# A change to a kernel

A Trainium2 kernel in raw Bass. Each change is traced through the code before it is run; then its result is given, and at the end why.

## The kernel

This version passes the check below. Lines that stand in the diff are not repeated here, as marked.

~~~python
from contextlib import ExitStack
import concourse.bass as bass
import concourse.mybir as mybir
ALU = mybir.AluOpType
ACT = mybir.ActivationFunctionType
AX_X = mybir.AxisListType.X
F32 = mybir.dt.float32
F32R = mybir.dt.float32r
I32 = mybir.dt.int32
U32 = mybir.dt.uint32
P = 128
LANG_BIAS = 5.0
# ... lines 13 to 75 stand in the diff
        top_at = sb("top_at", [P, NT, 2], F32)
        margin = sb("margin", [P, NT], F32)
        e_margin = sb("e_margin", [P, NT], F32)
        half_den = sb("half_den", [P, NT], F32)
        weight = sb("weight", [P, NT, 2], F32)
        chosen = sb("chosen", [P, NT, 2, E], F32)
        chosen_w = sb("chosen_w", [P, NT, 2, E], F32)
        gates = sb("gates", [P, NT, E], F32)
        gated = sb("gated", [P, NT, ER], F32)
        z_b = sb("z_b", [P, 3, O], F32)
        square = sb("square", [P, 2, O], F32)
        norm2 = sb("norm2", [P, NT, 2], F32)
        norm = sb("norm", [P, NT, 2], F32)
# ... lines 89 to 98 stand in the diff
        p_in = sem("p_in")
        lang_in = sem("lang_in")
        hi_done = sem("hi_done")
        lo_done = sem("lo_done")
        pB_done = sem("pB_done")
# ... lines 104 to 117 stand in the diff
        gated_done = sem("gated_done")
        gt_done = sem("gt_done")
        gt_hi_done = sem("gt_hi_done")
        gt_lo_done = sem("gt_lo_done")
        u_done = sem("u_done")
        u_hi_done = sem("u_hi_done")
        u_lo_done = sem("u_lo_done")
        z_done = sem("z_done")
        m_done = sem("m_done")
        zb_done = sem("zb_done")
        z_squared = sem("z_squared")
        m_squared = sem("m_squared")
        norm_done = sem("norm_done")
        gamma_step = sem("gamma_step")
# ... lines 132 to 151 stand in the diff
            for h in range(2):
                tiles = slice(h * HT, (h + 1) * HT)
                sp.dma_start(x_out[:, tiles, :], x_rows[:, tiles, :]).then_inc(xt_in[h], 16)
            for t in range(NT):
                sp.wait_ge(out_done, t + 1)
                sp.dma_start(out[t * P:(t + 1) * P, :], x_out[:, t, :]).then_inc(stored, 16)
            sp.wait_ge(stored, 16 * NT)
        @block.gpsimd
        def _(pool):
            pool.dma_start(lang_i[:], lang).then_inc(lang_in, 16)
            pool.dma_start(p_col[:], p_rows).then_inc(p_in, 16)
            pool.memset(ident[:], 0.0).then_inc(zeroed, 1)
            pool.iota(experts[:], pattern=[[1, E]], base=0, channel_multiplier=0,
                      allow_small_or_imprecise_dtypes=True).then_inc(experts_done, 1)
            pool.wait_ge(zeroed, 1)
            pool.affine_select(out=ident[:], in_=ident[:], compare_op=ALU.not_equal, fill=1.0, base=0,
                               pattern=[[-1, P]], channel_multiplier=1).then_inc(ident_done, 1)
            for t in range(NT):
                if t % HT == 0:
                    pool.wait_ge(xt_in[t // HT], 16)
                pool.wait_ge(zb_done, t + 1)
# ... lines 173 to 200 stand in the diff
                    act.wait_ge(z_squared, t)
                act.activation(square[:, 0, :], z_b[:, t % 3, :], ACT.Square,
                               accum_out=norm2[:, t, 0:1]).then_inc(z_squared, 1)
            def square_m(t):
# ... lines 205 to 244 stand in the diff
            u_high(1)
            for t in range(5, NT):
                square_z(t)
                square_m(t - 1)
# ... lines 249 to 323 stand in the diff
                if t == 0:
                    dve.wait_ge(bias_in, 16)
# ... lines 326 to 368 stand in the diff
            u_low(1)
            for t in range(5, NT):
                add_bias(t)
                finish(t - 1)
# ... lines 373 to 503 stand in the diff
           L0_ffn_p_scores):
    import numpy as np
    import concourse.bacc as bacc
    from concourse.bass_utils import run_bass_kernel_spmd
    x, W, Wr, A, B, V, b, C, G, p = (np.asarray(a) for a in (
        x, L0_cond_W, L0_cond_Wr, L0_cond_A, L0_cond_B, L0_ffn_W, L0_ffn_b, L0_ffn_A, L0_ffn_B, L0_ffn_p_scores))
    lang = np.asarray(itok_B_0_7)
    O, D = W.shape
    E, R, _ = A.shape
# ... lines 513 to 524 stand in the diff
    arrays = {name: np.ascontiguousarray(a) for name, a in arrays.items()}
    nc = bacc.Bacc("TRN2", target_bir_lowering=False, num_devices=1)
    args = [nc.dram_tensor(name, a.shape, mybir.dt.from_np(a.dtype), kind="ExternalInput").ap()
            for name, a in arrays.items()]
    out = nc.dram_tensor("out", (T, D), mybir.dt.float32, kind="ExternalOutput").ap()
    lora_ffn_kernel(nc, *args, out)
    r = run_bass_kernel_spmd(nc, [arrays], core_ids=[0])
    return r.results[0]["out"].reshape(x.shape)
~~~

## The check

Each version is built for the chip and then run in the instruction-level simulator with its race detector on. The run must end, and the outputs must be finite and agree with the reference within bounds. A version can fail by a data race, a semaphore race, a deadlock, NaN or inf, wrong values, a read of memory that it has not written, or a refusal by the build. The simulator fills memory that was never written with NaN and refuses most reads of bytes that still belong to an earlier tile.

## Change 1, to the kernel above

~~~diff
--- before.py
+++ after.py
@@ -13,63 +13,64 @@
 SCALING = 32.0 / 16.0
 C_CLAMP = 0.5
 EPS = 1e-6
-def lora_ffn_kernel(nc: bass.Bass, x_tok, x_feat, w_fold, a_route, ffn_B, ffn_b, p_rows, lang, out):
+def lora_ffn_kernel(nc: bass.Bass, x_tok, xa_0, x_1, w_fold, ffn_B, ffn_b, p_rows, lang, out):
     T, D = x_tok.shape
-    O = ffn_B.shape[1]
-    ER = ffn_B.shape[0]
-    E = a_route.shape[2] - ER
-    R = ER // E
+    ER, O = ffn_B.shape
     KC = D // P
     FC = KC + 1
     W = D + ER
     NT = T // P
     HT = NT // 2
     HALF = HT * P
-    HL = ER + E
+    HL = xa_0.shape[2] - HALF
+    E = HL - ER
+    R = ER // E
     assert D == O == HALF == 512 and ER == P and FC * P == W
-    GROUPS = [(0, 1, 2), (3, 4, 5), (6, 7)]
-    GROUP_BANK = [7, 0, 1]
-    Z_BANKS = (2, 3, 4)
-    M_BANKS = (5, 6)
-    GT_BANK = (7, 0)
-    U_BANK = (6, 1)
-    U_FOLD_BANKS = (5, 6)
-    SPLITS = [("fold", 0), ("fold", 1), ("route", 0), ("x", 0), ("fold", 2), ("fold", 3), ("x", 1), ("B", 0)]
-    def split_no(*key):
-        return SPLITS.index(key) + 1
+    HI, LO = 0, 1
+    PRODUCTS = ((HI, HI), (HI, LO), (LO, HI))
+    PIECES = [(0, 0, 512, 0, 0), (0, 512, 128, 1, 0), (1, 0, 384, 1, 128), (1, 384, 256, 2, 0),
+              (2, 0, 256, 2, 256), (2, 256, 384, 3, 0), (3, 0, 384, 4, 0), (3, 384, 256, 5, 0),
+              (4, 0, 256, 5, 256), (4, 256, 384, 6, 0)]
+    assert sum(p[2] for p in PIECES) == FC * W
+    HL_BANK = 0
+    M_BANKS = (0, 1)
+    Z_BANKS = (4, 5, 6)
+    GT_BANK = (7, 2)
+    U_BANK = (7, 3)
+    def pieces_of_block(b):
+        return max(n for n, p in enumerate(PIECES) if p[0] == b) + 1
+    def pieces_of_bank(b):
+        return max(n for n, p in enumerate(PIECES) if p[3] == b) + 1
+    SPLITS = ["x0 0", "x0 1", "x0 2", "x0 3", "fold 0", "fold 1", "fold 2", "fold 3", "x1", "B"]
+    def split_no(name):
+        return SPLITS.index(name) + 1
     with ExitStack() as ctx:
         def sb(name, shape, dt):
             return ctx.enter_context(nc.sbuf_tensor(name, shape, dt))
         def sem(name):
             return ctx.enter_context(nc.semaphore(name))
+        xa_f = sb("xa_f", [P, KC, HALF + HL], F32)
+        x1_f = sb("x1_f", [P, KC, HALF], F32)
         fold_f = sb("fold_f", [P, KC, 2 * W], F32)
-        route_f = sb("route_f", [P, KC, HL], F32)
-        x_f = sb("x_f", [P, 2, KC, HALF], F32)
         B_f = sb("B_f", [P, O], F32)
         x_out = sb("x_out", [P, NT, D], F32)
         bias_b = sb("bias_b", [P, O], F32)
         p_col = sb("p_col", [P, 1], F32)
         lang_i = sb("lang_i", [P, NT], I32)
-        fold_hi = sb("fold_hi", [P, KC, 2 * W], F32R)
-        fold_lo = sb("fold_lo", [P, KC, 2 * W], F32R)
-        route_hi = sb("route_hi", [P, KC, HL], F32R)
-        route_lo = sb("route_lo", [P, KC, HL], F32R)
-        x_hi = sb("x_hi", [P, 2, KC, HALF], F32R)
-        x_lo = sb("x_lo", [P, 2, KC, HALF], F32R)
+        xa = sb("xa", [P, KC, 2, HALF + HL], F32R)
+        x1 = sb("x1", [P, 2, KC, HALF], F32R)
+        fold = sb("fold", [P, KC, 2, 2 * W], F32R)
         pB_f = sb("pB_f", [P, O], F32)
-        B_hi = sb("B_hi", [P, O], F32R)
-        B_lo = sb("B_lo", [P, O], F32R)
-        mz_hi = sb("mz_hi", [P, FC, O], F32R)
-        mz_lo = sb("mz_lo", [P, FC, O], F32R)
-        mu_hi = sb("mu_hi", [P, FC, ER], F32R)
-        mu_lo = sb("mu_lo", [P, FC, ER], F32R)
-        gt_hi = sb("gt_hi", [P, 2, HALF], F32R)
-        gt_lo = sb("gt_lo", [P, 2, HALF], F32R)
-        u_hi = sb("u_hi", [P, 2, HALF], F32R)
-        u_lo = sb("u_lo", [P, 2, HALF], F32R)
+        pB = sb("pB", [P, 2, O], F32R)
+        M = sb("M", [P, FC, 2, W], F32R)
+        gt = sb("gt", [P, 2, 2, HALF], F32R)
+        u = sb("u", [P, 2, 2, HALF], F32R)
         ident = sb("ident", [P, P], F32)
         experts = sb("experts", [P, E], F32)
+        lang_hit = sb("lang_hit", [P, NT, E], F32)
         lang_bias = sb("lang_bias", [P, NT, E], F32)
+        hl_part = sb("hl_part", [P, NT, HL], F32)
+        hl = sb("hl", [P, NT, HL], F32)
         logits = sb("logits", [P, NT, E], F32)
         top8 = sb("top8", [P, NT, 8], F32)
         top8_at = sb("top8_at", [P, NT, 8], U32)
@@ -89,10 +90,10 @@
         m_den = sb("m_den", [P, NT], F32)
         m_inv = sb("m_inv", [P, NT], F32)
         gamma = sb("gamma", [P, NT], F32)
-        bank = [ctx.enter_context(nc.psum_tensor(f"bank{i}", [P, 512], F32)) for i in range(8)]
+        ps = ctx.enter_context(nc.psum_tensor("ps", [P, 8, 512], F32))
+        xa_in = [sem(f"xa_in{k}") for k in range(KC)]
         fold_in = [sem(f"fold_in{k}") for k in range(KC)]
-        route_in = sem("route_in")
-        x_in = [sem(f"x_in{h}") for h in range(2)]
+        x1_in = sem("x1_in")
         xt_in = [sem(f"xt_in{h}") for h in range(2)]
         B_in = sem("B_in")
         bias_in = sem("bias_in")
@@ -104,14 +105,12 @@
         zeroed = sem("zeroed")
         ident_done = sem("ident_done")
         experts_done = sem("experts_done")
-        lang_f_done = sem("lang_f_done")
-        fold_z = sem("fold_z")
-        fold_u = sem("fold_u")
-        mz_hi_done = sem("mz_hi_done")
-        mz_lo_done = sem("mz_lo_done")
-        mu_hi_done = sem("mu_hi_done")
-        mu_lo_done = sem("mu_lo_done")
+        piece_done = sem("piece_done")
+        M_hi_done = sem("M_hi_done")
+        M_lo_done = sem("M_lo_done")
         hl_done = sem("hl_done")
+        hl_part_done = sem("hl_part_done")
+        hl_summed = sem("hl_summed")
         gate_step = sem("gate_step")
         margin_done = sem("margin_done")
         exp_done = sem("exp_done")
@@ -132,20 +131,14 @@
         xz_done = sem("xz_done")
         out_done = sem("out_done")
         stored = sem("stored")
-        def hl_at(t):
-            g = next(g for g, tiles in enumerate(GROUPS) if t in tiles)
-            c = GROUPS[g].index(t) * HL
-            return bank[GROUP_BANK[g]][:, c:c + HL]
         block = ctx.enter_context(nc.Block())
         @block.sync
         def _(sp):
-            sp.dma_start(fold_f[:, 0, :], w_fold[0]).then_inc(fold_in[0], 16)
-            sp.dma_start(fold_f[:, 1, :], w_fold[1]).then_inc(fold_in[1], 16)
-            sp.dma_start(route_f[:], a_route).then_inc(route_in, 16)
-            sp.dma_start(x_f[:, 0], x_feat[0]).then_inc(x_in[0], 16)
-            sp.dma_start(fold_f[:, 2, :], w_fold[2]).then_inc(fold_in[2], 16)
-            sp.dma_start(fold_f[:, 3, :], w_fold[3]).then_inc(fold_in[3], 16)
-            sp.dma_start(x_f[:, 1], x_feat[1]).then_inc(x_in[1], 16)
+            for k in range(KC):
+                sp.dma_start(xa_f[:, k, :], xa_0[k]).then_inc(xa_in[k], 16)
+            for k in range(KC):
+                sp.dma_start(fold_f[:, k, :], w_fold[k]).then_inc(fold_in[k], 16)
+            sp.dma_start(x1_f[:], x_1).then_inc(x1_in, 16)
             sp.dma_start(B_f[:], ffn_B).then_inc(B_in, 16)
             sp.dma_start(bias_b[:], ffn_b.partition_broadcast(P)).then_inc(bias_in, 16)
             x_rows = x_tok.rearrange("(t p) d -> p t d", p=P)
@@ -173,28 +166,27 @@
                 pool.tensor_tensor(x_out[:, t, :], x_out[:, t, :], z_b[:, t % 3, :], ALU.add).then_inc(xz_done, 1)
         @block.scalar
         def _(act):
-            def split_hi(key, raw, hi, landed):
+            def split_hi(hi, raw, landed):
                 act.wait_ge(landed, 16)
                 act.activation(hi, raw, ACT.Copy).then_inc(hi_done, 1)
-            def exp_margin(g):
-                act.wait_ge(margin_done, g + 1)
-                t0, t1 = GROUPS[g][0], GROUPS[g][-1] + 1
-                act.activation(e_margin[:, t0:t1], margin[:, t0:t1], ACT.Exp).then_inc(exp_done, 1)
-            def fold_z_hi(b):
-                act.wait_ge(fold_z, b + 1)
-                act.activation(mz_hi[:, b, :], bank[b][:], ACT.Copy).then_inc(mz_hi_done, 1)
-            def fold_u_hi(n):
-                act.wait_ge(fold_u, n + 1)
-                dst = mu_hi[:, 0:KC, :] if n == 0 else mu_hi[:, KC, :]
-                src = bank[U_FOLD_BANKS[0]][:].rearrange("p (b c) -> p b c", b=KC) if n == 0 else \
-                    bank[U_FOLD_BANKS[1]][:, 0:ER]
-                act.activation(dst, src, ACT.Copy).then_inc(mu_hi_done, 1)
-            def gated_hi(h):
-                act.wait_ge(gt_done, h + 1)
-                act.activation(gt_hi[:, h, :], bank[GT_BANK[h]][:], ACT.Copy).then_inc(gt_hi_done, 1)
-            def u_high(h):
-                act.wait_ge(u_done, h + 1)
-                act.activation(u_hi[:, h, :], bank[U_BANK[h]][:], ACT.Copy).then_inc(u_hi_done, 1)
+            def hl_high_low(half):
+                act.wait_ge(hl_done, half + 1)
+                act.activation(hl_part[:, half * HT:(half + 1) * HT, :], ps[:, HL_BANK:HL_BANK + HT, HL:2 * HL],
+                               ACT.Copy).then_inc(hl_part_done, 1)
+            def exp_margin(half):
+                act.wait_ge(margin_done, half + 1)
+                tiles = slice(half * HT, (half + 1) * HT)
+                act.activation(e_margin[:, tiles], margin[:, tiles], ACT.Exp).then_inc(exp_done, 1)
+            def M_high(n):
+                b, c, w, bank, at = PIECES[n]
+                act.wait_ge(piece_done, n + 1)
+                act.activation(M[:, b, HI, c:c + w], ps[:, bank, at:at + w], ACT.Copy).then_inc(M_hi_done, 1)
+            def gated_high(half):
+                act.wait_ge(gt_done, half + 1)
+                act.activation(gt[:, half, HI, :], ps[:, GT_BANK[half], :], ACT.Copy).then_inc(gt_hi_done, 1)
+            def u_high(half):
+                act.wait_ge(u_done, half + 1)
+                act.activation(u[:, half, HI, :], ps[:, U_BANK[half], :], ACT.Copy).then_inc(u_hi_done, 1)
             def square_z(t):
                 act.wait_ge(zb_done, t + 1)
                 if t >= 1:
@@ -205,40 +197,38 @@
                 act.wait_ge(m_done, t + 1)
                 if t >= 1:
                     act.wait_ge(m_squared, t)
-                act.activation(square[:, 1, :], bank[M_BANKS[t % 2]][:], ACT.Square,
+                act.activation(square[:, 1, :], ps[:, M_BANKS[t % 2], :], ACT.Square,
                                accum_out=norm2[:, t, 1:2]).then_inc(m_squared, 1)
                 act.wait_ge(z_squared, t + 1)
                 act.wait_ge(m_squared, t + 1)
                 act.activation(norm[:, t, :], norm2[:, t, :], ACT.Sqrt).then_inc(norm_done, 1)
-            split_hi("fold 0", fold_f[:, 0, :], fold_hi[:, 0, :], fold_in[0])
-            split_hi("fold 1", fold_f[:, 1, :], fold_hi[:, 1, :], fold_in[1])
-            split_hi("route", route_f[:], route_hi[:], route_in)
-            split_hi("x 0", x_f[:, 0], x_hi[:, 0], x_in[0])
-            split_hi("fold 2", fold_f[:, 2, :], fold_hi[:, 2, :], fold_in[2])
-            split_hi("fold 3", fold_f[:, 3, :], fold_hi[:, 3, :], fold_in[3])
+            for k in range(KC):
+                split_hi(xa[:, k, HI, :], xa_f[:, k, :], xa_in[k])
+            split_hi(fold[:, 0, HI, :], fold_f[:, 0, :], fold_in[0])
+            split_hi(fold[:, 1, HI, :], fold_f[:, 1, :], fold_in[1])
+            hl_high_low(0)
+            split_hi(fold[:, 2, HI, :], fold_f[:, 2, :], fold_in[2])
+            split_hi(fold[:, 3, HI, :], fold_f[:, 3, :], fold_in[3])
             exp_margin(0)
-            split_hi("x 1", x_f[:, 1], x_hi[:, 1], x_in[1])
+            split_hi(x1[:, HI], x1_f[:], x1_in)
             act.wait_ge(p_in, 16)
             act.wait_ge(B_in, 16)
             act.activation(pB_f[:], B_f[:], ACT.Copy, scale=p_col[:, 0:1]).then_inc(pB_done, 1)
             act.wait_ge(pB_done, 1)
-            act.activation(B_hi[:], pB_f[:], ACT.Copy).then_inc(hi_done, 1)
-            for b in range(KC):
-                fold_z_hi(b)
-            fold_u_hi(0)
-            fold_z_hi(KC)
-            fold_u_hi(1)
+            act.activation(pB[:, HI, :], pB_f[:], ACT.Copy).then_inc(hi_done, 1)
+            gated_high(0)
+            for n in range(len(PIECES)):
+                M_high(n)
+            hl_high_low(1)
             exp_margin(1)
-            exp_margin(2)
-            gated_hi(0)
+            square_z(0)
             u_high(0)
-            square_z(0)
             square_z(1)
+            square_m(0)
             square_z(2)
-            square_m(0)
+            square_m(1)
+            gated_high(1)
             square_z(3)
-            square_m(1)
-            gated_hi(1)
             square_m(2)
             square_z(4)
             square_m(3)
@@ -249,75 +239,69 @@
             square_m(NT - 1)
         @block.vector
         def _(dve):
-            steps = {"gate": 0, "gamma": 0}
-            def step(kind, instruction):
-                s = gate_step if kind == "gate" else gamma_step
-                steps[kind] += 1
+            steps = {gate_step: 0, gamma_step: 0}
+            def step(s, instruction):
+                steps[s] += 1
                 instruction.then_inc(s, 1)
-                dve.wait_ge(s, steps[kind])
-            def split_lo(key, raw, hi, lo):
-                dve.wait_ge(hi_done, split_no(*key))
+                dve.wait_ge(s, steps[s])
+            def split_lo(name, lo, raw, hi):
+                dve.wait_ge(hi_done, split_no(name))
                 dve.tensor_tensor(lo, raw, hi.bitcast(F32), ALU.subtract).then_inc(lo_done, 1)
             def language_bias():
                 dve.wait_ge(lang_in, 16)
                 dve.wait_ge(experts_done, 1)
                 ids = lang_i[:].unsqueeze(2).broadcast_to([P, NT, E])
                 nums = experts[:].unsqueeze(1).broadcast_to([P, NT, E])
-                step("gate", dve.tensor_tensor(chosen[:, :, 0, :], ids, nums, ALU.is_equal))
-                step("gate", dve.tensor_scalar(lang_bias[:], chosen[:, :, 0, :], LANG_BIAS, None, ALU.mult))
-            def gate_group(g):
-                tiles = GROUPS[g]
-                t0, t1, n = tiles[0], tiles[-1] + 1, len(tiles)
-                hl = bank[GROUP_BANK[g]][:, 0:n * HL].rearrange("p (t c) -> p t c", c=HL)
-                dve.wait_ge(hl_done, g + 1)
-                step("gate", dve.tensor_tensor(logits[:, t0:t1, :], hl[:, :, ER:HL], lang_bias[:, t0:t1, :], ALU.add))
-                for t in tiles:
+                step(gate_step, dve.tensor_tensor(lang_hit[:], ids, nums, ALU.is_equal))
+                step(gate_step, dve.tensor_scalar(lang_bias[:], lang_hit[:], LANG_BIAS, None, ALU.mult))
+            def hl_sum(half):
+                tiles = slice(half * HT, (half + 1) * HT)
+                dve.wait_ge(hl_part_done, half + 1)
+                dve.tensor_tensor(hl[:, tiles, :], ps[:, HL_BANK:HL_BANK + HT, 0:HL], hl_part[:, tiles, :],
+                                  ALU.add).then_inc(hl_summed, 1)
+            def gate_half(half):
+                tiles = slice(half * HT, (half + 1) * HT)
+                dve.wait_ge(hl_summed, half + 1)
+                step(gate_step, dve.tensor_tensor(logits[:, tiles, :], hl[:, tiles, ER:HL], lang_bias[:, tiles, :],
+                                                  ALU.add))
+                for t in range(half * HT, (half + 1) * HT):
                     i = dve.max(top8[:, t, :], logits[:, t, :])
-                step("gate", i)
-                for t in tiles:
+                step(gate_step, i)
+                dve.tensor_tensor(margin[:, tiles], top8[:, tiles, 1], top8[:, tiles, 0],
+                                  ALU.subtract).then_inc(margin_done, 1)
+                for t in range(half * HT, (half + 1) * HT):
                     i = dve.max_index(top8_at[:, t, :], top8[:, t, :], logits[:, t, :])
-                dve.tensor_tensor(margin[:, t0:t1], top8[:, t0:t1, 1], top8[:, t0:t1, 0],
-                                  ALU.subtract).then_inc(margin_done, 1)
-                step("gate", i)
-                step("gate", dve.tensor_copy(top_at[:, t0:t1, :], top8_at[:, t0:t1, 0:2]))
-                nums = experts[:].unsqueeze(1).unsqueeze(1).broadcast_to([P, n, 2, E])
-                at = top_at[:, t0:t1, :].unsqueeze(3).broadcast_to([P, n, 2, E])
-                dve.tensor_tensor(chosen[:, t0:t1], nums, at, ALU.is_equal).then_inc(gate_step, 1)
-                steps["gate"] += 1
-                dve.wait_ge(exp_done, g + 1)
-                step("gate", dve.tensor_scalar(half_den[:, t0:t1], e_margin[:, t0:t1], 1.0, 1.0 / SCALING,
-                                               ALU.add, ALU.mult))
-                step("gate", dve.reciprocal(weight[:, t0:t1, 0], half_den[:, t0:t1]))
-                step("gate", dve.tensor_tensor(weight[:, t0:t1, 1], e_margin[:, t0:t1], weight[:, t0:t1, 0], ALU.mult))
-                wb = weight[:, t0:t1, :].unsqueeze(3).broadcast_to([P, n, 2, E])
-                step("gate", dve.tensor_tensor(chosen_w[:, t0:t1], chosen[:, t0:t1], wb, ALU.mult))
-                step("gate", dve.tensor_tensor(gates[:, t0:t1, :], chosen_w[:, t0:t1, 0, :], chosen_w[:, t0:t1, 1, :],
-                                               ALU.add))
-                for t in tiles:
-                    h = hl_at(t)[:, 0:ER].rearrange("p (e r) -> p e r", e=E)
-                    dve.tensor_tensor(gated[:, t, :].rearrange("p (e r) -> p e r", e=E), h,
-                                      gates[:, t, :].unsqueeze(2).broadcast_to([P, E, R]),
-                                      ALU.mult).then_inc(gated_done, 1)
-            def fold_z_lo(b):
-                dve.wait_ge(mz_hi_done, b + 1)
-                dve.tensor_tensor(mz_lo[:, b, :], bank[b][:], mz_hi[:, b, :].bitcast(F32),
-                                  ALU.subtract).then_inc(mz_lo_done, 1)
-            def fold_u_lo(n):
-                dve.wait_ge(mu_hi_done, n + 1)
-                if n == 0:
-                    dst, hi = mu_lo[:, 0:KC, :], mu_hi[:, 0:KC, :]
-                    src = bank[U_FOLD_BANKS[0]][:].rearrange("p (b c) -> p b c", b=KC)
-                else:
-                    dst, hi = mu_lo[:, KC, :], mu_hi[:, KC, :]
-                    src = bank[U_FOLD_BANKS[1]][:, 0:ER]
-                dve.tensor_tensor(dst, src, hi.bitcast(F32), ALU.subtract).then_inc(mu_lo_done, 1)
-            def gated_lo(h):
-                dve.wait_ge(gt_hi_done, h + 1)
-                dve.tensor_tensor(gt_lo[:, h, :], bank[GT_BANK[h]][:], gt_hi[:, h, :].bitcast(F32),
+                step(gate_step, i)
+                step(gate_step, dve.tensor_copy(top_at[:, tiles, :], top8_at[:, tiles, 0:2]))
+                nums = experts[:].unsqueeze(1).unsqueeze(1).broadcast_to([P, HT, 2, E])
+                at = top_at[:, tiles, :].unsqueeze(3).broadcast_to([P, HT, 2, E])
+                step(gate_step, dve.tensor_tensor(chosen[:, tiles], nums, at, ALU.is_equal))
+                dve.wait_ge(exp_done, half + 1)
+                step(gate_step, dve.tensor_scalar(half_den[:, tiles], e_margin[:, tiles], 1.0, 1.0 / SCALING,
+                                                  ALU.add, ALU.mult))
+                step(gate_step, dve.reciprocal(weight[:, tiles, 0], half_den[:, tiles]))
+                step(gate_step, dve.tensor_tensor(weight[:, tiles, 1], e_margin[:, tiles], weight[:, tiles, 0],
+                                                  ALU.mult))
+                wb = weight[:, tiles, :].unsqueeze(3).broadcast_to([P, HT, 2, E])
+                step(gate_step, dve.tensor_tensor(chosen_w[:, tiles], chosen[:, tiles], wb, ALU.mult))
+                step(gate_step, dve.tensor_tensor(gates[:, tiles, :], chosen_w[:, tiles, 0, :],
+                                                  chosen_w[:, tiles, 1, :], ALU.add))
+                dve.tensor_tensor(gated[:, tiles, :].rearrange("p t (e r) -> p t e r", e=E),
+                                  hl[:, tiles, 0:ER].rearrange("p t (e r) -> p t e r", e=E),
+                                  gates[:, tiles, :].unsqueeze(3).broadcast_to([P, HT, E, R]),
+                                  ALU.mult).then_inc(gated_done, 1)
+            def M_low(n):
+                b, c, w, bank, at = PIECES[n]
+                dve.wait_ge(M_hi_done, n + 1)
+                dve.tensor_tensor(M[:, b, LO, c:c + w], ps[:, bank, at:at + w],
+                                  M[:, b, HI, c:c + w].bitcast(F32), ALU.subtract).then_inc(M_lo_done, 1)
+            def gated_low(half):
+                dve.wait_ge(gt_hi_done, half + 1)
+                dve.tensor_tensor(gt[:, half, LO, :], ps[:, GT_BANK[half], :], gt[:, half, HI, :].bitcast(F32),
                                   ALU.subtract).then_inc(gt_lo_done, 1)
-            def u_low(h):
-                dve.wait_ge(u_hi_done, h + 1)
-                dve.tensor_tensor(u_lo[:, h, :], bank[U_BANK[h]][:], u_hi[:, h, :].bitcast(F32),
+            def u_low(half):
+                dve.wait_ge(u_hi_done, half + 1)
+                dve.tensor_tensor(u[:, half, LO, :], ps[:, U_BANK[half], :], u[:, half, HI, :].bitcast(F32),
                                   ALU.subtract).then_inc(u_lo_done, 1)
             def add_bias(t):
                 dve.wait_ge(z_done, t + 1)
@@ -326,43 +310,41 @@
                 if t >= 3:
                     dve.wait_ge(z_squared, t - 2)
                     dve.wait_ge(xz_done, t - 2)
-                dve.tensor_tensor(z_b[:, t % 3, :], bank[Z_BANKS[t % 3]][:], bias_b[:], ALU.add).then_inc(zb_done, 1)
+                dve.tensor_tensor(z_b[:, t % 3, :], ps[:, Z_BANKS[t % 3], :], bias_b[:], ALU.add).then_inc(zb_done, 1)
             def finish(t):
                 dve.wait_ge(norm_done, t + 1)
-                step("gamma", dve.tensor_scalar(m_den[:, t:t + 1], norm[:, t, 1:2], EPS, 1.0 / C_CLAMP,
-                                                ALU.add, ALU.mult))
-                step("gamma", dve.reciprocal(m_inv[:, t:t + 1], m_den[:, t:t + 1]))
-                step("gamma", dve.tensor_scalar(gamma[:, t:t + 1], norm[:, t, 0:1], m_inv[:, t:t + 1], 1.0,
-                                                ALU.mult, ALU.min))
+                step(gamma_step, dve.tensor_scalar(m_den[:, t:t + 1], norm[:, t, 1:2], EPS, 1.0 / C_CLAMP,
+                                                   ALU.add, ALU.mult))
+                step(gamma_step, dve.reciprocal(m_inv[:, t:t + 1], m_den[:, t:t + 1]))
+                step(gamma_step, dve.tensor_scalar(gamma[:, t:t + 1], norm[:, t, 0:1], m_inv[:, t:t + 1], 1.0,
+                                                   ALU.mult, ALU.min))
                 dve.wait_ge(xz_done, t + 1)
-                dve.scalar_tensor_tensor(out=x_out[:, t, :], in0=bank[M_BANKS[t % 2]][:], scalar=gamma[:, t:t + 1],
+                dve.scalar_tensor_tensor(out=x_out[:, t, :], in0=ps[:, M_BANKS[t % 2], :], scalar=gamma[:, t:t + 1],
                                          in1=x_out[:, t, :], op0=ALU.mult, op1=ALU.add).then_inc(out_done, 1)
-            split_lo(("fold", 0), fold_f[:, 0, :], fold_hi[:, 0, :], fold_lo[:, 0, :])
-            split_lo(("fold", 1), fold_f[:, 1, :], fold_hi[:, 1, :], fold_lo[:, 1, :])
-            split_lo(("route", 0), route_f[:], route_hi[:], route_lo[:])
-            split_lo(("x", 0), x_f[:, 0], x_hi[:, 0], x_lo[:, 0])
+            for k in range(KC):
+                split_lo(f"x0 {k}", xa[:, k, LO, :], xa_f[:, k, :], xa[:, k, HI, :])
+            split_lo("fold 0", fold[:, 0, LO, :], fold_f[:, 0, :], fold[:, 0, HI, :])
             language_bias()
-            split_lo(("fold", 2), fold_f[:, 2, :], fold_hi[:, 2, :], fold_lo[:, 2, :])
-            split_lo(("fold", 3), fold_f[:, 3, :], fold_hi[:, 3, :], fold_lo[:, 3, :])
-            gate_group(0)
-            split_lo(("x", 1), x_f[:, 1], x_hi[:, 1], x_lo[:, 1])
-            split_lo(("B", 0), pB_f[:], B_hi[:], B_lo[:])
-            for b in range(KC):
-                fold_z_lo(b)
-            fold_u_lo(0)
-            fold_z_lo(KC)
-            fold_u_lo(1)
-            gate_group(1)
-            gate_group(2)
-            gated_lo(0)
+            split_lo("fold 1", fold[:, 1, LO, :], fold_f[:, 1, :], fold[:, 1, HI, :])
+            hl_sum(0)
+            split_lo("fold 2", fold[:, 2, LO, :], fold_f[:, 2, :], fold[:, 2, HI, :])
+            split_lo("fold 3", fold[:, 3, LO, :], fold_f[:, 3, :], fold[:, 3, HI, :])
+            gate_half(0)
+            split_lo("x1", x1[:, LO], x1_f[:], x1[:, HI])
+            split_lo("B", pB[:, LO, :], pB_f[:], pB[:, HI, :])
+            gated_low(0)
+            for n in range(len(PIECES)):
+                M_low(n)
+            hl_sum(1)
+            gate_half(1)
+            add_bias(0)
             u_low(0)
-            add_bias(0)
             add_bias(1)
+            finish(0)
             add_bias(2)
-            finish(0)
+            finish(1)
+            gated_low(1)
             add_bias(3)
-            finish(1)
-            gated_lo(1)
             finish(2)
             add_bias(4)
             finish(3)
@@ -373,131 +355,111 @@
             finish(NT - 1)
         @block.tensor
         def _(pe):
-            PARTS = ((0, 0), (0, 1), (1, 0))
-            fold = (fold_hi, fold_lo)
-            route = (route_hi, route_lo)
-            x_T = (x_hi, x_lo)
-            mz = (mz_hi, mz_lo)
-            mu = (mu_hi, mu_lo)
-            gt = (gt_hi, gt_lo)
-            u_T = (u_hi, u_lo)
-            pB = (B_hi, B_lo)
+            def x_part(half, part, k, cols):
+                return xa[:, k, part, cols] if half == 0 else x1[:, part, k, cols]
+            def tile_cols(t):
+                return slice(t % HT * P, (t % HT + 1) * P)
+            def h_and_logits(half, k, t):
+                bank = HL_BANK + t % HT
+                pe.matmul(ps[:, bank, 0:2 * HL].rearrange("p (s c) -> p s c", s=2),
+                          x_part(half, HI, k, tile_cols(t)), xa[:, k, :, HALF:HALF + HL],
+                          start=(k == 0), stop=False, skip_group_check=True)
+                return pe.matmul(ps[:, bank, 0:HL], x_part(half, LO, k, tile_cols(t)),
+                                 xa[:, k, HI, HALF:HALF + HL],
+                                 start=False, stop=(k == KC - 1), skip_group_check=True)
             def fold_chunk(k):
-                for b in range(FC):
+                for n, (b, c, w, bank, at) in enumerate(PIECES):
                     rows = slice(b * P, (b + 1) * P)
-                    u_bank = bank[U_FOLD_BANKS[b // KC]]
-                    u_cols = slice(b % KC * ER, (b % KC + 1) * ER)
-                    for n, (i, j) in enumerate(PARTS):
-                        if b == 0 and n == 0:
-                            pe.wait_ge(hi_done, split_no("fold", k))
-                        if b == 0 and n == 1:
-                            pe.wait_ge(lo_done, split_no("fold", k))
-                        first, last = k == 0 and n == 0, k == KC - 1 and n == len(PARTS) - 1
-                        mm = pe.matmul(bank[b][:], fold[i][:, k, rows], fold[j][:, k, W:W + O],
-                                       start=first, stop=last)
-                        if last:
-                            mm.then_inc(fold_z, 1)
-                        mm = pe.matmul(u_bank[:, u_cols], fold[i][:, k, rows], fold[j][:, k, W + O:2 * W],
-                                       start=first and b % KC == 0, stop=last, skip_group_check=True)
-                        if last and b >= KC - 1:
-                            mm.then_inc(fold_u, 1)
-            def h_and_logits(g):
-                for t in GROUPS[g]:
-                    half, cols = t // HT, slice(t % HT * P, (t % HT + 1) * P)
-                    pe.wait_ge(lo_done, split_no("x", half))
-                    if t == GROUPS[g][0] and GROUP_BANK[g] < FC:
-                        pe.wait_ge(mz_lo_done, GROUP_BANK[g] + 1)
-                    for k in range(KC):
-                        for n, (i, j) in enumerate(PARTS):
-                            mm = pe.matmul(hl_at(t), x_T[i][:, half, k, cols], route[j][:, k, :],
-                                           start=(k == 0 and n == 0), stop=(k == KC - 1 and n == len(PARTS) - 1),
-                                           skip_group_check=True)
-                mm.then_inc(hl_done, 1)
+                    for i, j in PRODUCTS:
+                        if n == 0 and (i, j) == (HI, HI):
+                            pe.wait_ge(hi_done, split_no(f"fold {k}"))
+                        if n == 0 and (i, j) == (HI, LO):
+                            pe.wait_ge(lo_done, split_no(f"fold {k}"))
+                        first = k == 0 and (i, j) == PRODUCTS[0]
+                        if first:
+                            if bank < HT:
+                                pe.wait_ge(hl_summed, 1)
+                        mm = pe.matmul(ps[:, bank, at:at + w], fold[:, k, i, rows], fold[:, k, j, W + c:W + c + w],
+                                       start=first and at == 0, stop=(k == KC - 1 and (i, j) == PRODUCTS[-1]),
+                                       skip_group_check=True)
+                    if k == KC - 1:
+                        mm.then_inc(piece_done, 1)
             def transpose_gated(half):
+                pe.wait_ge(gated_done, half + 1)
                 for t in range(half * HT, (half + 1) * HT):
-                    pe.wait_ge(gated_done, t + 1)
-                    if t == half * HT:
-                        g = GROUP_BANK.index(GT_BANK[half])
-                        pe.wait_ge(gated_done, GROUPS[g][-1] + 1)
-                    mm = pe.transpose(bank[GT_BANK[half]][:, t % HT * P:(t % HT + 1) * P], gated[:, t, :], ident[:])
+                    mm = pe.transpose(ps[:, GT_BANK[half], tile_cols(t)], gated[:, t, :], ident[:])
                 mm.then_inc(gt_done, 1)
-            def z_of_x(t):
-                b = Z_BANKS[t % 3]
-                half, cols = t // HT, slice(t % HT * P, (t % HT + 1) * P)
+            def z_tile(t):
+                bank, half = Z_BANKS[t % 3], t // HT
                 if t >= 3:
                     pe.wait_ge(zb_done, t - 2)
-                for k in range(KC):
+                else:
+                    pe.wait_ge(M_lo_done, pieces_of_bank(bank))
+                for k in range(FC):
                     if t == 0:
-                        pe.wait_ge(mz_lo_done, max(b, k) + 1)
-                    for n, (i, j) in enumerate(PARTS):
-                        if t < 3 and k == 0 and n == 0:
-                            pe.wait_ge(mz_lo_done, max(b, k) + 1)
-                        pe.matmul(bank[b][:], x_T[i][:, half, k, cols], mz[j][:, k, :],
-                                  start=(k == 0 and n == 0), stop=False)
-            def z_of_gated(t):
-                half, cols = t // HT, slice(t % HT * P, (t % HT + 1) * P)
-                pe.wait_ge(gt_lo_done, half + 1)
-                pe.wait_ge(mz_lo_done, FC)
-                for n, (i, j) in enumerate(PARTS):
-                    mm = pe.matmul(bank[Z_BANKS[t % 3]][:], gt[i][:, half, cols], mz[j][:, KC, :],
-                                   start=False, stop=(n == len(PARTS) - 1))
+                        pe.wait_ge(M_lo_done, pieces_of_block(k))
+                    if k == KC:
+                        pe.wait_ge(gt_lo_done, half + 1)
+                    for i, j in PRODUCTS:
+                        lhs = x_part(half, i, k, tile_cols(t)) if k < KC else gt[:, half, i, tile_cols(t)]
+                        mm = pe.matmul(ps[:, bank, :], lhs, M[:, k, j, 0:O],
+                                       start=(k == 0 and (i, j) == PRODUCTS[0]),
+                                       stop=(k == KC and (i, j) == PRODUCTS[-1]))
                 mm.then_inc(z_done, 1)
-            def u_of_x(half):
-                pe.wait_ge(mu_lo_done, 2)
-                if half == 1:
-                    pe.wait_ge(gated_done, NT)
-                for k in range(KC):
-                    for n, (i, j) in enumerate(PARTS):
-                        pe.matmul(bank[U_BANK[half]][:], mu[i][:, k, :], x_T[j][:, half, k, :],
-                                  start=(k == 0 and n == 0), stop=False)
-            def u_of_gated(half):
-                pe.wait_ge(gt_lo_done, half + 1)
-                for n, (i, j) in enumerate(PARTS):
-                    mm = pe.matmul(bank[U_BANK[half]][:], mu[i][:, KC, :], gt[j][:, half, :],
-                                   start=False, stop=(n == len(PARTS) - 1))
+            def u_half(half):
+                for k in range(FC):
+                    if k == (0 if half == 0 else KC):
+                        pe.wait_ge(gt_lo_done, half + 1)
+                    for i, j in PRODUCTS:
+                        rhs = x_part(half, j, k, slice(0, HALF)) if k < KC else gt[:, half, j, :]
+                        mm = pe.matmul(ps[:, U_BANK[half], :], M[:, k, i, O:W], rhs,
+                                       start=(k == 0 and (i, j) == PRODUCTS[0]),
+                                       stop=(k == KC and (i, j) == PRODUCTS[-1]))
                 mm.then_inc(u_done, 1)
             def m_tile(t):
-                half, cols = t // HT, slice(t % HT * P, (t % HT + 1) * P)
-                pe.wait_ge(u_lo_done, half + 1)
+                half = t // HT
+                if t % HT == 0:
+                    pe.wait_ge(u_lo_done, half + 1)
                 if t == 0:
-                    pe.wait_ge(lo_done, split_no("B", 0))
+                    pe.wait_ge(lo_done, split_no("B"))
+                    pe.wait_ge(hl_summed, 2)
                 if t >= 2:
                     pe.wait_ge(out_done, t - 1)
-                for n, (i, j) in enumerate(PARTS):
-                    mm = pe.matmul(bank[M_BANKS[t % 2]][:], u_T[i][:, half, cols], pB[j][:],
-                                   start=(n == 0), stop=(n == len(PARTS) - 1))
+                for i, j in PRODUCTS:
+                    mm = pe.matmul(ps[:, M_BANKS[t % 2], :], u[:, half, i, tile_cols(t)], pB[:, j, :],
+                                   start=((i, j) == PRODUCTS[0]), stop=((i, j) == PRODUCTS[-1]))
                 mm.then_inc(m_done, 1)
+            for k in range(KC):
+                pe.wait_ge(lo_done, split_no(f"x0 {k}"))
+                for t in range(HT):
+                    mm = h_and_logits(0, k, t)
+            mm.then_inc(hl_done, 1)
             fold_chunk(0)
             fold_chunk(1)
-            h_and_logits(0)
             fold_chunk(2)
-            fold_chunk(3)
-            h_and_logits(1)
-            h_and_logits(2)
-            z_of_x(0)
-            z_of_x(1)
-            u_of_x(0)
-            z_of_x(2)
             pe.wait_ge(ident_done, 1)
             transpose_gated(0)
-            u_of_gated(0)
-            z_of_gated(0)
-            z_of_gated(1)
-            z_of_gated(2)
+            fold_chunk(3)
+            pe.wait_ge(lo_done, split_no("x1"))
+            for t in range(HT, NT):
+                pe.wait_ge(M_lo_done, pieces_of_bank(HL_BANK + t % HT))
+                for k in range(KC):
+                    mm = h_and_logits(1, k, t)
+            mm.then_inc(hl_done, 1)
+            z_tile(0)
+            u_half(0)
+            z_tile(1)
             m_tile(0)
-            z_of_x(3)
-            z_of_gated(3)
+            z_tile(2)
             m_tile(1)
             transpose_gated(1)
+            z_tile(3)
             m_tile(2)
-            z_of_x(4)
-            z_of_gated(4)
+            z_tile(4)
             m_tile(3)
-            u_of_x(1)
-            u_of_gated(1)
+            u_half(1)
             for t in range(5, NT):
-                z_of_x(t)
-                z_of_gated(t)
+                z_tile(t)
                 m_tile(t - 1)
             m_tile(NT - 1)
 def kernel(x, itok_B_0_7, L0_cond_W, L0_cond_Wr, L0_cond_A, L0_cond_B, L0_ffn_W, L0_ffn_b, L0_ffn_A, L0_ffn_B,
@@ -513,12 +475,13 @@
     T = x.shape[0] * x.shape[1]
     KC, HALF = D // P, T // 2
     x_tok = x.reshape(T, D)
-    x_feat = x_tok.reshape(2, HALF, KC, P).transpose(0, 3, 2, 1)
+    x_feat = x_tok.reshape(2, HALF, KC, P).transpose(0, 2, 3, 1)
     w_fold = np.concatenate([W, B.transpose(1, 0, 2).reshape(O, E * R), V.T, C.transpose(1, 0, 2).reshape(O, E * R)],
                             axis=1).reshape(KC, P, -1)
-    a_route = np.concatenate([A.reshape(E * R, D).T, Wr.T], axis=1).reshape(KC, P, -1).transpose(1, 0, 2)
+    a_route = np.concatenate([A.reshape(E * R, D).T, Wr.T], axis=1).reshape(KC, P, -1)
+    xa_0 = np.concatenate([x_feat[0], a_route], axis=2)
     arrays = {
-        "x_tok": x_tok, "x_feat": x_feat, "w_fold": w_fold, "a_route": a_route,
+        "x_tok": x_tok, "xa_0": xa_0, "x_1": x_feat[1].transpose(1, 0, 2), "w_fold": w_fold,
         "ffn_B": G.reshape(E * R, O), "ffn_b": b, "p_rows": np.repeat(p, R).reshape(P, 1),
         "lang": np.repeat(lang, x.shape[1]).reshape(T // P, P).T,
     }
~~~

### Trace

1. Hunks in order.
   - Signature: `x_feat`/`a_route` become `xa_0` and `x_1`. E is now derived from HL.
   - Constants: `PIECES` packs ten fold pieces into banks 0-6. HL uses banks 0-3, M 0-1, Z 4-6, GT (7,2), U (7,3).
   - Buffers: `xa`, `x1`, `fold`, `M`, `gt`, `u`, `pB` join the hi/lo pairs. `hl`, `hl_part` and `lang_hit` are new, and PSUM is one tensor `ps`.
   - Semaphores: `piece_done`, `M_hi_done`, `M_lo_done`, `hl_part_done` and `hl_summed` replace the fold ones.
   - Sync: four `xa_f` loads, four `fold_f` loads, one `x1_f` load.
   - Scalar, vector, tensor: routing by halves, fold by pieces, z and u undivided.
   - Host: layouts follow.

2. Shapes. HALF=512, so HT=4 and NT=8. The language ids carry the suffix `0_7` and `SCALING = 32.0 / 16.0`, which point to E=8, R=16, HL=136. `xa_0` is (4,128,648) and `x_feat[1].transpose(1, 0, 2)` is (128,4,512); both match their tiles. The first routing matmul writes 2·136=272 columns, inside one 512-column bank.

3. Does SBUF fit? Bytes per partition:
   - Raw loads: xa_f 10368, x1_f 8192, fold_f 20480, B_f 2048, x_out 16384, bias 2048, p_col and lang_i 36: 59556.
   - Splits: xa 20736, x1 16384, fold 40960, pB_f 2048, pB 4096, M 25600, gt 8192, u 8192: running 185764.
   - ident and experts 544, lang_hit and lang_bias 512, hl_part and hl 8704: 195524.
   - logits 256, top8 and top8_at 512, top_at 64, three margin-like 96, weight 64, chosen pair 1024, gates 256, gated 4096: 201892.
   - z_b 6144, square 4096, norms 128, three gamma-like 96: 212356.

   The limit is about 212,800, so about 450 bytes remain. Padding small tensors to 32 bytes adds 28. It fits with E=8.

4. Routing, half 0. For each k, four tiles go to banks 0-3. The first matmul has `start=(k == 0)` over columns 0:272 and the second adds lo·hi to 0:136. Columns 136:272 hold hi·lo. `hl_high_low(0)` waits `hl_done` 1 and copies those; `hl_sum(0)` waits `hl_part_done` 1 and adds them to 0:136. The vector instruction has one PSUM input, which is legal. Columns 136:272 never get `stop`, but `skip_group_check=True` is given, and the Trainium skill states that `last_mm` has no effect.

5. Can fold chunk 0 overwrite routing sums? `if bank < HT: pe.wait_ge(hl_summed, 1)` stands before each first write. Scalar reaches `hl_high_low(0)` after fold 1, and vector reaches `hl_sum(0)` after fold 1; neither needs a fold matmul. No cycle.

6. Written bits. At k=0, piece 1 (bank 1, at 0) starts and clears the bank; piece 2 (bank 1, at 128) has start False and overwrites on clear bits. Pieces 3/4 (bank 2) and 7/8 (bank 5) behave alike. The at=0 piece always comes first and later chunks never start. Widths sum to 3200 = 5·640. Values are right.

7. Fold evacuation is where banks are shared. PE at k=3 runs piece by piece:
   `if k == KC - 1: mm.then_inc(piece_done, 1)`.
   Scalar runs `act.wait_ge(piece_done, n + 1)` and then reads `ps[:, bank, at:at + w]`.
   - n=0: `piece_done` 1, reads bank 0; PE moves on to bank 1. Separate banks.
   - n=1: `piece_done` 2, reads bank 1 columns 0:128. PE's next instructions are piece 2's three matmuls, writing bank 1 columns 128:512. What holds them back? Inside `fold_chunk(3)` the remaining waits are `hi_done`/`lo_done` for n=0 only; `first` is false for k=3, so `hl_summed` is not consulted. Nothing orders the read against the writes.
   - n=3: reads bank 2 columns 0:256 while piece 4 writes 256:512 of bank 2.
   - n=7: reads bank 5 columns 0:256 while piece 8 writes 256:512.

8. Do disjoint columns save it? The Trainium skill's PSUM page says two engines on one bank and 32-partition quadrant collide even at disjoint columns, and that guarding must be by bank. Both accesses span 128 partitions. `M_low(1)` waits only `M_hi_done` 2, so it too can meet piece 2's matmuls, as well as `M_high(2)` reading bank 1 on the scalar engine.

9. Could timing separate them? After piece 0, `M_high(0)` occupies scalar with 512 columns while PE runs three 128-column and then three 384-column matmuls. These spans are of similar length, so overlap is plausible; no line forbids it. The old code gave each z block a bank, read its u bank only after all four blocks, and `transpose_gated` waited for a whole routing group on a bank although per-tile waits already covered the overlapping bytes in half 0. That is a bank-level discipline the piece waits drop.

10. Half 1 routing: `pieces_of_bank` gives 1, 3, 5, 6 for banks 0-3, so `M_lo_done` covers every reader before the write. `z_tile(0..2)` wait 7, 9, 10 for banks 4-6, and `pieces_of_block` ends at 10. These are whole-bank waits.

11. Gating and transposes. `hl_summed` and `gate_step` waits precede their reads. Bank 7 is fresh for the first transpose; `u_half(0)` waits `gt_lo_done` 1. Bank 2 for the second transpose and bank 3 for `u_half(1)` follow `hl_summed` 2, taken in `m_tile(0)`. `ident_done` stands first.

12. Deadlock in the tail. Vector: add_bias(0), u_low(0), add_bias(1), finish(0), add_bias(2), finish(1), gated_low(1). Scalar: square_z(0), u_high(0), square_z(1), square_m(0), square_z(2), square_m(1), gated_high(1). PE reaches m_tile(1) and `transpose_gated(1)` before z_tile(3) asks for `gt_lo_done` 2. m_tile(2) needs `out_done` 1, from finish(0). All progress; for t=5..7 z waits `zb_done` t-2 and m waits `out_done` t-2 for tile t-1, both already due.

13. Weighing. Arithmetic, data order by bytes, space and progress all hold. The fault met first is the unordered PE write against the scalar read in bank 1 during `fold_chunk(3)`, repeated in banks 2 and 5. It is unordered by the waits on every schedule, though a byte-only detector would not see it. The forecast is a PSUM bank conflict.

Verdict before the run: it fails with a data race (chance of passing: 37 in 100).

### Result

The version failed with a data race.

~~~text
PsumBankConflict: PSUM bank conflict (core 0): Activation READ(ps) and the earlier PE WRITE(ps) both use PSUM bank 1, partitions 0-31, and nothing orders them: the earlier instruction is PE instruction #135 and engine Activation is only synchronized with PE instructions through #132.
Prior Instruction I-616 :  PE Matmult out=[dt.float32@ps_set+640:[[4096, 128], [1, 384]]] in=[dt.float32r@fold_set+8320:[[10240, 128], [1, 384]], dt.float32r@fold_set+9088:[[10240, 128], [1, 128]]] start_tensor_calc=False stop_tensor_calc=True tile_size=(128, 128) tile_position=(0, 0)  update:S[piece_done]++1
Current Instruction I-144 : ACT Activation wait:S[piece_done]>=2 out=[dt.float32r@M_set+512:[[6400, 128], [1, 128]]] in=[dt.float32@ps_set+512:[[4096, 128], [1, 128]], 0, 1, 0] func=ActivationFunctionType.Copy  update:S[M_hi_done]++1
~~~

## Trying a fix

Step 7 finds it. PE matmul #135 writes 384 columns at `ps` offset 640, piece 2; the Activation reads 128 columns at 512, piece 1, after `piece_done` 2, ordered only through #132. Waits must cover the bank, including the `M_low` reads of step 8.

~~~diff
--- before.py
+++ after.py
@@ -180,5 +180,5 @@
             def M_high(n):
                 b, c, w, bank, at = PIECES[n]
-                act.wait_ge(piece_done, n + 1)
+                act.wait_ge(piece_done, pieces_of_bank(bank))
                 act.activation(M[:, b, HI, c:c + w], ps[:, bank, at:at + w], ACT.Copy).then_inc(M_hi_done, 1)
             def gated_high(half):
@@ -293,5 +293,5 @@
             def M_low(n):
                 b, c, w, bank, at = PIECES[n]
-                dve.wait_ge(M_hi_done, n + 1)
+                dve.wait_ge(M_hi_done, pieces_of_bank(bank))
                 dve.tensor_tensor(M[:, b, LO, c:c + w], ps[:, bank, at:at + w],
                                   M[:, b, HI, c:c + w].bitcast(F32), ALU.subtract).then_inc(M_lo_done, 1)
~~~

Scalar now waits for counts 3, 5 and 9 before reading shared banks 1, 2 and 5, so every fold matmul of the bank is earlier. Vector waits for the same counts of `M_hi_done`, which separates the two readers. No cycle arises: chunk 3 on PE waits for no M copy, and `M_high` never waits for `M_low`. Later PE reuse already waits for `M_lo_done` by bank. A hidden fault elsewhere in the rewritten kernel remains the main risk. Chance of passing: 87 in 100.

The patched version passed the check.

The run confirms that ordering the copies by bank clears the reported conflict and that no second fault stops the check; the patched version was not run on a chip. The patch cures the fault. It gives up the overlap of the copies of pieces 1, 3 and 7 with their bank mates' matmuls, and of `M_low` on those pieces with `M_high` on their bank mates. The `M_high` hunk already puts `M_low(1)` after piece 2's matmuls, because `M_hi_done` 2 now follows `piece_done` 3. The `M_low` hunk closes the other pair of step 8, `M_low(1)` against `M_high(2)`. No run tested either hunk alone.

## Why change 1 failed

The deciding rule, in the message and on the Trainium skill's PSUM page, is that a TensorE write and a ScalarE read of one bank and quadrant must be ordered, disjoint columns included. Before the change `if last and b >= KC - 1:` kept `fold_u` back until the first u bank was complete. The page measured such overlaps as `PSUM_COLLISION`, with mostly wrong data for the reader, so on a chip the fold results could be wrong whenever the accesses overlap; this kernel was not run on a chip.

The trace in hindsight. The forecast of the trace was right. Steps 7 and 8 decided it. The message settles step 9's doubt: the check asks whether anything orders the two accesses, not whether they meet in time.

Recounted: 3200 = 5·640 holds; the running sums 59556, 185764, 195524, 201892 and 212356 hold for E=8, and so does a remainder of about 450. The waits 1, 3, 5, 6 and 7, 9, 10 hold. One clause of step 12 is false: with HT=4, `z_tile(3)` lies in half 0 and asks for `gt_lo_done` 1; the first to ask for 2 is `z_tile(4)`, which also comes after `transpose_gated(1)`, so the step's conclusion stands.

Step 2's E=8, and step 3 with it, rested on a guess from the language suffix, as E is not printed. The vector-against-PE and vector-against-scalar pairs of step 8 are likely conflicts too, not named by the message; the patched version orders both by bank.

To carry over. When results are repacked so that two pieces share a PSUM bank, check that any two accesses to it from different engines in one 32-partition quadrant are ordered, two reads included. A semaphore that counts only the reader's own columns does not order its read against later writes to the other piece.
